# A change to a kernel

A Trainium2 kernel in Tile. Each change is traced through the code before it is run; then its result is given, and at the end why.

## The inputs

From the reference program:

~~~python
kernel_name = 'mk_seq_preln_d1_jaxref_r4_56402a'
_drawn_inputs = setup_inputs
def setup_inputs(seed: int=0):
    np.random.seed(seed)
    _w = jnp.asarray
    def _L0_attn_setup():
        import jax, jax.numpy as jnp
        import numpy as np
        EMBED_DIM = 512
        NUM_HEADS = 32
        HEAD_DIM = EMBED_DIM // NUM_HEADS
        BATCH = 2
        SEQ_LEN = 512
        key = jax.random.key(seed)
        ks = jax.random.split(key, 5)
        scale = 1.0 / np.sqrt(EMBED_DIM)
        x = jax.random.normal(ks[0], (BATCH, SEQ_LEN, EMBED_DIM), dtype=jnp.float32)
        Wq = jax.random.normal(ks[1], (EMBED_DIM, EMBED_DIM), dtype=jnp.float32) * scale
        Wk = jax.random.normal(ks[2], (EMBED_DIM, EMBED_DIM), dtype=jnp.float32) * scale
        Wv = jax.random.normal(ks[3], (EMBED_DIM, EMBED_DIM), dtype=jnp.float32) * scale
        Wo = jax.random.normal(ks[4], (EMBED_DIM, EMBED_DIM), dtype=jnp.float32) * scale
        return {'x': x, 'Wq': Wq, 'Wk': Wk, 'Wv': Wv, 'Wo': Wo}
    _L0_attn_in = _L0_attn_setup()
    def _L0_ffn_setup():
        import jax, jax.numpy as jnp
        import numpy as np
        HIDDEN = 512
        INTER = 1376
        LUT_SIZE = 16
        def _ghost_linear(x, idx, lut):
            w = lut[idx]
            return jnp.einsum('bsh,oh->bso', x, w)
        key = jax.random.key(seed)
        k_x, k_lut, k_g, k_u, k_d = jax.random.split(key, 5)
        x = jax.random.normal(k_x, (2, 1024, HIDDEN), dtype=jnp.float32)
        lut = jax.random.normal(k_lut, (LUT_SIZE,), dtype=jnp.float32) * 0.02
        gate_idx = jax.random.randint(k_g, (INTER, HIDDEN), 0, LUT_SIZE, dtype=jnp.int32)
        up_idx = jax.random.randint(k_u, (INTER, HIDDEN), 0, LUT_SIZE, dtype=jnp.int32)
        down_idx = jax.random.randint(k_d, (HIDDEN, INTER), 0, LUT_SIZE, dtype=jnp.int32)
        return {'x': x, 'lut': lut, 'gate_idx': gate_idx, 'up_idx': up_idx, 'down_idx': down_idx}
    _L0_ffn_in = _L0_ffn_setup()
    _d = {'L0_attn_x': _L0_attn_in['x'], 'L0_attn_Wq': _L0_attn_in['Wq'], 'L0_attn_Wk': _L0_attn_in['Wk'], 'L0_attn_Wv': _L0_attn_in['Wv'], 'L0_attn_Wo': _L0_attn_in['Wo'], 'L0_ffn_lut': _L0_ffn_in['lut'], 'L0_ffn_gate_idx': _L0_ffn_in['gate_idx'], 'L0_ffn_up_idx': _L0_ffn_in['up_idx'], 'L0_ffn_down_idx': _L0_ffn_in['down_idx']}
    _x0 = _d['L0_attn_x']
    _d['L0_attn_x'] = jax.random.normal(jax.random.fold_in(jax.random.key(seed), 1), (2, 2048, 512), dtype=_x0.dtype)
    del _x0
    return _d
def setup_inputs(seed=0):
    import zlib
    import numpy as np
    out = dict(_drawn_inputs(seed))
    spreads = {}
    factors = {}
    for name, (base, spread) in spreads.items():
        noise = np.random.default_rng([zlib.crc32(name.encode()), seed]).standard_normal(out[name].shape)
        drawn = base * np.exp(spread * noise) if base else spread * noise
        out[name] = jnp.asarray(drawn.astype(out[name].dtype))
    for name, factor in factors.items():
        out[name] = (out[name] * factor).astype(out[name].dtype)
    return out
~~~

## The kernel

This version passes the check below. Parts that the changes do not touch are left out, as marked.

~~~python
from contextlib import ExitStack
import concourse.bass as bass
import concourse.tile as tile
from concourse import mybir
from concourse._compat import with_exitstack
from concourse.masks import make_identity
F32 = mybir.dt.float32
BF16 = mybir.dt.bfloat16
I32 = mybir.dt.int32
I16 = mybir.dt.int16
AF = mybir.ActivationFunctionType
ALU = mybir.AluOpType
AX = mybir.AxisListType
ENG = mybir.EngineType
PSUM = bass.MemoryType.PSUM
DRAM = bass.MemoryType.DRAM
P = 128
H = 256
EPS = 1e-5
QK_SCALE = 0.25
@with_exitstack
def tile_attn_ffn(
# ... lines 23 to 34 left out
):
    nc = tc.nc
    B, S, E = x.shape
    KB = E // P
    NLUT = lut.shape[1]
    INTER = down_idx.shape[0]
    J = 4
    CH = J * P
    NCH = B * S // CH
    CPB = S // CH
    NBLK = NCH * J
    NPR = NCH // 2
    FT = [(f, min(P, INTER - f)) for f in range(0, INTER, P)]
    NFT = len(FT)
    NPAIR = NFT // 2
    assert E == 512 and NLUT == 16 and S % CH == 0 and NFT == 2 * NPAIR + 1
    assert B == 2 and NCH == 8
    Q = 32
    xr = x.rearrange("b s e -> (b s) e").rearrange("(c p j) e -> c p j e", p=P, j=J)
# ... lines 54 to 57 left out
    const = ctx.enter_context(tc.tile_pool(name="const", bufs=1))
    small = ctx.enter_context(tc.tile_pool(name="small", bufs=3))
    wdp = ctx.enter_context(tc.tile_pool(name="wdp", bufs=1))
    dram = ctx.enter_context(tc.tile_pool(name="dram", bufs=1, space=DRAM))
    ident = const.tile([P, P], F32, tag="ident", name="ident")
    lut_sb = const.tile([P, NLUT], F32, tag="lut", name="lut_sb")
    lut_x = const.tile([P, NLUT // 2], I32, tag="lutx", name="lut_x")
    eps_sb = const.tile([P, 1], F32, tag="eps", name="eps_sb")
    lut_i = lut_sb.bitcast(I32)
    wd = wdp.tile([P, NFT, E], F32, tag="wd", name="wd")
    nd = dram.tile([NCH, P, KB, J, P], F32, tag="nd", name="nd")
    xnd = dram.tile([NCH, P, KB, J, P], F32, tag="xnd", name="xnd")
    hd = dram.tile([NCH, NFT, P, CH], F32, tag="hd", name="hd")
    keep = tc.alloc_tile_pool(name="keep", bufs=1)
    def room(tag, name):
        return keep.tile([P, J, E], F32, tag=tag, name=name)
    wgu = tc.alloc_tile_pool(name="wgu", bufs=2)
    sums = tc.alloc_tile_pool(name="sums", bufs=10)
    gub = tc.alloc_tile_pool(name="gub", bufs=1, side="right")
    xnp = tc.alloc_tile_pool(name="xnp", bufs=1, side="right")
    def sub(dest, a, b):
        nc.vector.tensor_tensor(dest, a, b, ALU.subtract)
    def add(dest, a, b):
        nc.vector.tensor_tensor(dest, a, b, ALU.add)
    class Norm:
        def __init__(self, c, name, back=None):
            self.name, self.back = f"{name}{c}", back
            if back:
                self.std, self.mean = back.rstd, back.nmr
            self.rstd = const.tile([P, J], F32, tag=f"rstd_{self.name}", name=f"rstd_{self.name}")
            self.nmr = const.tile([P, J], F32, tag=f"nmr_{self.name}", name=f"nmr_{self.name}")
            self.minus, self.scale = -1.0, 1.0
        def stats(self, j, block):
            if j == 0:
                self.mv = small.tile([P, J, 2], F32, tag="mv", name=f"mv_{self.name}")
                self.r0 = small.tile([P, J], F32, tag="r0", name=f"r0_{self.name}")
                self.q = small.tile([P, J], F32, tag="q", name=f"q_{self.name}")
            st = small.tile([P, 6], F32, tag="st", name=f"st_{self.name}_{j}")
            nc.vector.bn_stats(st, block)
            nc.vector.bn_aggr(self.mv[:, j, :], st)
        def sums(self, j, total, block):
            if j == 0:
                self.mv = small.tile([P, J, 2], F32, tag="mv", name=f"mv_{self.name}")
                self.r0 = small.tile([P, J], F32, tag="r0", name=f"r0_{self.name}")
                self.q = small.tile([P, J], F32, tag="q", name=f"q_{self.name}")
            mean, var = self.mv[:, j, 0:1], self.mv[:, j, 1:2]
            junk = xnp.tile([P, E], BF16, tag="junk", name=f"junk_{self.name}_{j}", bufs=1)
            nc.scalar.mul(mean, total, -1.0 / E)
            nc.scalar.activation(junk, block, AF.Square, bias=mean, accum_out=var)
            self.minus, self.scale = 1.0, 1.0 / E
        def sqrt(self, a, b):
            nc.scalar.activation(self.r0[:, a:b], self.mv[:, a:b, 1], AF.Sqrt, bias=eps_sb, scale=self.scale)
        def first(self, block):
            self.xn = xnp.tile([P, KB, 2, P], F32, tag="xn", name=f"xn_{self.name}_0", bufs=2)
            x = block.rearrange("p (i e) -> p i e", i=KB)
            half = KB // 2
            self.rest(0, 1, lambda: nc.vector.tensor_scalar(
                self.xn[:, half:, 0, :], x[:, half:, :], self.mv[:, 0, 0:1], self.rstd[:, 0:1],
                ALU.subtract, ALU.mult,
            ))
            nc.scalar.activation(
                self.xn[:, :half, 0, :], x[:, :half, :], AF.Identity,
                bias=self.nmr[:, 0:1], scale=self.rstd[:, 0:1],
            )
        def rest(self, a, b, between=lambda: None):
            r0, q = self.r0[:, a:b], self.q[:, a:b]
            mean, var = self.mv[:, a:b, 0], self.mv[:, a:b, 1]
# ... lines 125 to 127 left out
            if self.scale != 1.0:
                nc.vector.tensor_scalar_mul(var, var, self.scale)
            stt(q, var, EPS, r0, ALU.add, ALU.mult)
            stt(q, q, -0.5, r0, ALU.mult, ALU.mult)
            stt(rstd, q, 1.5, r0, ALU.add, ALU.mult)
            between()
            stt(nmr, mean, self.minus, rstd, ALU.mult, ALU.mult)
            if self.back:
                nc.vector.reciprocal(self.std[:, a:b], rstd)
                nc.vector.tensor_scalar_mul(self.mean[:, a:b], mean, -self.minus)
        def pair(self, j, block, quarters=False):
            if j % 2 == 0:
                self.xn = xnp.tile([P, KB, 2, P], F32, tag="xn", name=f"xn_{self.name}_{j}", bufs=2)
            to = self.xn[:, :, j % 2, :]
            if quarters:
                to = to.rearrange("p i (m a) -> p m i a", a=Q)
                block = block.rearrange("p (m i a) -> p m i a", i=KB, a=Q)
            else:
                block = block.rearrange("p (i e) -> p i e", i=KB)
            self.normed(j, block, to)
            return self.xn
        def store(self, j, dest):
            if j % 2:
                nc.scalar.dma_start(dest[:, :, j - 1 : j + 1, :], self.xn)
        def undone(self, j, xn, to):
            nc.scalar.activation(
                to.rearrange("p (m i a) -> p i m a", i=KB, a=Q),
                xn.rearrange("p i (m a) -> p i m a", a=Q), AF.Identity,
                bias=self.mean[:, j : j + 1], scale=self.std[:, j : j + 1],
            )
        def normed(self, j, block, to):
            nc.scalar.activation(
                to, block, AF.Identity, bias=self.nmr[:, j : j + 1],
                scale=self.rstd[:, j : j + 1],
            )
    class Job:
        def __init__(self, name, rows, cols, load, dest, after, gate):
            self.name, self.rows, self.cols = name, rows, cols
            self.load, self.dest, self.after, self.gate = load, dest, after, gate
        def fetch(self, queue=nc.gpsimd):
            self.idx = gub.tile([P, 1024], I32, tag="idx", name=f"idx_{self.name}", bufs=2)[
                : self.rows, : self.cols
            ]
            self.load(queue, self.idx)
        def cast(self):
            self.b3 = self.bits("b3", 2)
            nc.scalar.copy(self.b3, self.idx)
        def bits(self, tag, bufs):
            t = gub.tile([P, 1024], I16, tag=tag, name=f"{tag}_{self.name}", bufs=bufs)
            return t[: self.rows, : self.cols]
        def ops(self):
            rows, f, idx, b3 = self.rows, self.cols / 1024, self.idx, self.b3
            vec = nc.vector
            w = self.dest()
            b1, b2 = self.bits("b1", 1), self.bits("b2", 1)
            vec.tensor_scalar(b1, b3, 2, None, ALU.bitwise_and)
            vec.tensor_scalar(b2, b3, 4, None, ALU.bitwise_and)
            yield 0.2 + 0.54 * f
            vec.tensor_scalar(idx, idx, 31, 31, ALU.logical_shift_left, ALU.arith_shift_right)
            yield 0.1 + 0.55 * f
            vec.tensor_scalar(b3, b3, 8, None, ALU.bitwise_and)
            yield 0.1 + 0.27 * f
            masks = [None, b1, b2, b3]
            def pick(level, at, dest):
                if level == 1:
                    k = at // 2
                    vec.tensor_scalar(
                        dest.bitcast(I32), idx, lut_x[:rows, k : k + 1],
                        lut_i[:rows, at : at + 1], ALU.bitwise_and, ALU.bitwise_xor,
                    )
                    yield 0.2 + 0.55 * f
                    return
                yield from pick(level - 1, at, dest)
                half = 1 << (level - 1)
                t = gub.tile(
                    [P, 1024], F32, tag="pick", name=f"{self.name}_{level}_{at}", bufs=3
                )[:rows, : self.cols]
                yield from pick(level - 1, at + half, t)
                vec.copy_predicated(dest, masks[level - 1], t)
                yield 0.1 + 1.17 * f
            yield from pick(4, 0, w)
            yield from self.after()
    gu = {}
    passed = [0]
    def gu_job(f):
        f0, rows = FT[f]
        n = KB * rows
        def load(queue, idx):
            queue.dma_start(idx[:, :n], gate_idx[:, KB * f0 : KB * f0 + n])
            queue.dma_start(idx[:, n:], up_idx[:, KB * f0 : KB * f0 + n])
        def dest():
            gu[f] = {
                "w": wgu.tile([P, 2, KB, P], F32, tag="w", name=f"w_{f}"),
                "s": wgu.tile([P, 3, 2, P], F32, tag="s", name=f"s_{f}"),
            }
            flat = gu[f]["w"].rearrange("p g k r -> p (g k r)")[:, : 2 * n]
            gu[f]["flat"] = flat
            return flat
        def after():
            flat = gu[f]["flat"].rearrange("p (g k r) -> p g k r", g=2, k=KB)
            a11, a12 = flat[:, 0, 0:2, :], flat[:, 0, 2:4, :]
            a21, a22 = flat[:, 1, 0:2, :], flat[:, 1, 2:4, :]
            s1, s2, s4 = (gu[f]["s"][:, q, :, :rows] for q in range(3))
            for op, d, u, v in (
                (add, s1, a21, a22), (sub, s2, s1, a11), (sub, a21, a11, a21), (sub, s4, a12, s2)
            ):
                op(d, u, v)
                yield 0.42
            gu[f].update(
                {"11": a11, "12": a12, "S3": a21, "22": a22, "S1": s1, "S2": s2, "S4": s4}
            )
        return Job(f"gu{f}", P, 2 * n, load, dest, after, lambda: f < 2 + passed[0])
    def down_job(i, n=1):
        f0, rows = FT[i]
        def load(queue, idx):
            queue.dma_start(
                idx.rearrange("p (o e) -> p o e", o=n),
                down_idx[f0 : f0 + n * rows, :].rearrange("(o p) e -> p o e", o=n),
            )
        def dest():
            return wd[:rows, i : i + n, :].rearrange("p o e -> p (o e)")
        return Job(f"wd{i}", rows, n * E, load, dest, lambda: iter(()), lambda: True)
    jobs = [gu_job(0), gu_job(1), down_job(0, 2), down_job(2, 2), down_job(4), gu_job(2)]
    for i in range(5, NFT):
        jobs += [gu_job(i - 2), down_job(i)]
    jobs += [gu_job(f) for f in range(NFT - 2, NFT)]
    def looked_up():
        for i, job in enumerate(jobs):
            while not job.gate():
                yield None
            if i == 0:
                job.cast()
            for k, cost in enumerate(job.ops()):
                yield cost
                if k == 9 and i + 1 < len(jobs):
                    jobs[i + 1].cast()
            if i + 2 < len(jobs):
                jobs[i + 2].fetch()
    lookup = looked_up()
    owed = [0.0]
    def pump(us):
        owed[0] = min(owed[0] + us, 2 * us + 1.0)
        while owed[0] > 0:
            cost = next(lookup, None)
            if cost is None:
                return
            owed[0] -= cost
# ... lines 275 to 279 left out
    for c in range(2, 4):
        nc.sync.dma_start(xc[c], xr[c])
    jobs[0].fetch(nc.sync)
    for c in range(4, NCH):
        nc.sync.dma_start(xc[c], xr[c])
    jobs[1].fetch(nc.sync)
    def load_weight(src, tag, name):
        t = room(tag, name)
        nc.sync.dma_start(t, src.rearrange("(k p) f -> p k f", p=P))
        return t
    nc.gpsimd.memset(eps_sb, EPS)
    make_identity(nc, ident)
    nc.scalar.activation(small.tile([P, 1], F32, tag="warm", name="warm"), eps_sb, AF.Sqrt)
    pps = tc.alloc_tile_pool(name="pps", bufs=1, space=PSUM)
    def bank(name):
        return pps.tile([P, E], F32, tag="ps", name=name, bufs=8)
# ... lines 296 to 304 left out
    STORED = 3
# ... lines 306 to 318 left out
    class Operand(dict):
        def __init__(self, name, todo):
            self.name, self.todo = name, [lambda op=op: op() for op in todo]
        def new(self, tag):
            self[tag] = sums.tile([P, 2, H], F32, tag="e", name=f"{tag}_{self.name}")
            return self[tag]
    def left(t, name, order=("S2", "S4", "S1")):
        a11, a21 = t[:, 0:2, :H], t[:, 0:2, H:]
        a12, a22 = t[:, 2:4, :H], t[:, 2:4, H:]
        def s3():
            for tag in order:
                o.new(tag)
            sub(a21, a11, a21)
            o.update({"11": a11, "12": a12, "22": a22, "S3": a21})
# ... lines 333 to 336 left out
        return o
    def right(t, name, order=("T2", "T4", "T1")):
        b11, b12 = t[:, 0:2, :H], t[:, 0:2, H:]
        b21, b22 = t[:, 2:4, :H], t[:, 2:4, H:]
        def t3():
            for tag in order:
                o.new(tag)
            sub(b12, b22, b12)
            o.update({"11": b11, "21": b21, "22": b22, "T3": b12})
# ... lines 346 to 351 left out
    def gram_out(b):
        gs[b] = room(f"sq{b}", f"g_{b}")
        for i in range(KB):
            nc.scalar.copy(gs[b][:, i, i * P :], gp[b][i][:, i * P :])
    def gram_mirror(b):
        g, copies = gs[b], []
        for m in range(1, KB):
            ps = bank(f"gt_{b}_{m}")
            for i in range(m):
                nc.tensor.transpose(
                    ps[:, i * P : (i + 1) * P], g[:, i, m * P : (m + 1) * P], ident
                )
            copies.append(lambda d=g[:, m, : m * P], u=ps[:, : m * P]: nc.scalar.copy(d, u))
        return copies
    def stats1(c, *js):
        for j in js:
            ln1[c].stats(j, xc[c][:, j, :])
# ... lines 369 to 382 left out
    def second(a):
        stats1(1, a, a + 1)
        ln1[1].sqrt(a, a + 2)
        ln1[1].rest(a, a + 2)
    second(0)
    lut_pairs = lut_i.rearrange("p (k two) -> p k two", two=2)
    ahead = []
    to_store = [divmod(k, J) for k in range(STORED * J)]
    def n_stored():
        c, j = to_store.pop(0)
        t = sums.tile([P, E], F32, tag="e", name=f"n_{c}_{j}")
        ln1[c].normed(j, xc[c][:, j, :], t)
        nc.scalar.dma_start(nd[c][:, :, j, :], t.rearrange("p (i e) -> p i e", i=KB))
    for c in range(1, NCH):
        for j in range(J):
            gram(c, j)
            if c in (CPB - 1, CPB + 1, CPB + 2):
                n_stored()
            if c == 1 and j == 0:
                second(2)
            if c + 1 < NCH and j < 2:
                for i in (2 * j, 2 * j + 1):
                    ln1[c + 1].stats(i, xc[c + 1][:, i, :])
            elif c + 1 < NCH and j == 2:
                ln1[c + 1].sqrt(0, J)
                pump(0.6)
                ln1[c + 1].rest(0, J)
                pump(0.6)
            elif ahead and c > STORED + 2:
                for op in ahead[:4]:
                    op()
                del ahead[:4]
            else:
                pump(1.9)
            if c == 1 and j == 2:
                nc.vector.tensor_tensor(
                    lut_x, lut_pairs[:, :, 0], lut_pairs[:, :, 1], ALU.bitwise_xor
                )
            if c == CPB and j == 1:
                gram_out(0)
            if c == CPB + 1 and j == 3:
                wk_sb = load_weight(wk, "a0", "wk_sb")
                wq_sb = load_weight(wq, "a1", "wq_sb")
                wk_ops = right(wk_sb, "wk")
                ahead += wk_ops.todo
            if c == CPB and j == 3:
                copies = gram_mirror(0)
            if c == CPB + 1 and j == 1:
                for copy in copies:
                    copy()
                g_ops = [left(gs[0], "g_0")]
                ahead += g_ops[0].todo
    class Square:
        def __init__(self, a, b, dest, name):
            self.a, self.b, self.name = a, b, name
            self.c11, self.c12 = dest[:, 0:2, :H], dest[:, 0:2, H:]
            self.c21, self.c22 = dest[:, 2:4, :H], dest[:, 2:4, H:]
        def mm(self, ps, a, b, first):
            for m in range(2):
                for k in range(2):
                    nc.tensor.matmul(
                        ps[:, m, :], self.a[a][:, k, m * P : (m + 1) * P], self.b[b][:, k, :],
                        start=first and m == k == 0, stop=k == 1,
                        skip_group_check=not (first and m == 0),
                    )
        def view(self, tag):
            return bank(f"{tag}_{self.name}").rearrange("p (m h) -> p m h", m=2)
        def a1(self):
            self.u = self.view("ea")
            self.mm(self.u, "11", "11", True)
            nc.scalar.copy(self.c11, self.u)
        def c1(self):
            self.v = self.view("ec")
            self.mm(self.v, "S3", "T3", True)
            nc.scalar.copy(self.c22, self.v)
        def a2(self):
            self.mm(self.u, "S2", "T2", False)
            nc.scalar.copy(self.c21, self.u)
        def b1(self):
            w = self.view("eb")
            self.mm(w, "12", "21", True)
            add(self.c11, w, self.c11)
        def c2(self):
            self.mm(self.v, "22", "T4", False)
            add(self.c21, self.v, self.c21)
        def a3(self):
            self.mm(self.u, "S1", "T1", False)
            add(self.c22, self.u, self.c22)
        def a4(self):
            self.mm(self.u, "S4", "22", False)
            nc.scalar.copy(self.c12, self.u)
    before = [None]
    def square(a, b, dest, name, beside, rate=(0.7,) * 7):
        u = Square(a, b, dest, name)
        last, before[0] = before[0], u
        stages = [u.a1, u.c1, last.a4 if last else lambda: None, u.a2, u.b1, u.c2, u.a3]
        for i, stage in enumerate(stages):
            stage()
            for op in beside.get(i, ()):
                op()
            pump(rate[i])
    class Softmax:
        def __init__(self, a, name):
            self.a, self.name = a, name
            def cols(tag):
                return small.tile([P, KB], F32, tag=tag, name=f"{tag}_{name}")
            self.mx, self.nb, self.sum, self.inv = (cols(t) for t in ("mx", "nb", "sum", "inv"))
        def exp(self, h):
            r = slice(2 * h, 2 * h + 2)
            nc.vector.reduce_max(self.mx[:, r], self.a[:, r, :], axis=AX.X)
            nc.vector.tensor_scalar_mul(self.nb[:, r], self.mx[:, r], -QK_SCALE)
            for m in range(2 * h, 2 * h + 2):
                nc.scalar.activation(
                    self.a[:, m, :], self.a[:, m, :], AF.Exp, bias=self.nb[:, m : m + 1],
                    scale=QK_SCALE, accum_out=self.sum[:, m : m + 1],
                )
        def end(self, h):
            r = slice(2 * h, 2 * h + 2)
            nc.vector.reciprocal(self.inv[:, r], self.sum[:, r])
            for m in range(2 * h, 2 * h + 2):
                nc.scalar.activation(
                    self.a[:, m, :], self.a[:, m, :], AF.Copy, scale=self.inv[:, m : m + 1]
                )
# ... lines 506 to 509 left out
    p1 = [room(f"a{2 + b}", f"p1_{b}") for b in range(B)]
# ... lines 511 to 539 left out
    t1 = [room(f"a{2 + b}", f"t1_{b}") for b in range(B)]
# ... lines 541 to 550 left out
    xb, xs = {}, {}
    def block(k):
        return xc[k // J][:, k % J, :]
    def reload(t, rows, queue):
        rows = rows.rearrange("(t b) i j e -> i b t (j e)", b=Q)
        t = t.rearrange("p t (j e) -> p t (j e)", e=P)
        for i in range(KB):
            queue.dma_start(t[i * Q : (i + 1) * Q], rows[i])
        return t.rearrange("p t (j m a) -> p j m t a", j=J, a=Q)
    def turn(to, t):
        nc.vector.transpose(to.rearrange("p m (t b) -> p m t b", b=Q), t)
    N_AT = ("a0", "a1", "a0", "a1", "a2", "a3", "a1", "a3")
    def n_load(c):
        nls[c] = reload(room(N_AT[c], f"nl_{c}"), nd[c], nc.sync)
    def n_turned(k):
        if k < NBLK:
            nTs[k] = sums.tile([P, KB, P], F32, tag="e", name=f"nT_{k}")
            turn(nTs[k], nls[k // J][:, k % J])
    def y_product(k):
        ys[k] = bank(f"y_{k}")
        m = m_sb[k // (J * CPB)]
        for i in range(KB):
            nc.tensor.matmul(
                ys[k], nTs[k][:, i, :], m[:, i, :], start=(i == 0), stop=(i == KB - 1)
            )
    def added(k):
        c, j = divmod(k, J)
        total = small.tile([P, 1], F32, tag="total", name=f"total_{k}")
        nc.vector.scalar_tensor_tensor(
            block(k), ys[k], 1.0, block(k), ALU.mult, ALU.add, accum_out=total
        )
        ln2[c].sums(j, total, block(k))
        if j == J - 1:
            ln2[c].sqrt(0, J)
    def f_normed(k):
        c, j = divmod(k, J)
        ln2[c].pair(j, block(k), quarters=True)
        ln2[c].store(j, xnd[c])
    def f_place(k):
        c, j = divmod(k, J)
        if j == 0:
            xb[c] = room(f"x{c - 1}" if c else "a0", f"xb_{c}")
        return xb[c][:, :, j * P : (j + 1) * P]
    def f_load(c):
        fls[c] = reload(room(f"x{c}", f"fl_{c}"), xnd[c], nc.gpsimd)
    def f_turned(k):
        turn(f_place(k), fls[k // J][:, k % J])
    def f_sums(p):
        r = {}
        def half(tag, h):
            if tag not in r:
                r[tag] = halves.get(tag)
                if r[tag] is None:
                    r[tag] = halves[tag] = room(tag, f"xT_{tag}")
            return r[tag][:, 2 * h : 2 * h + 2, :]
        t1, t2, t4 = (half(*at) for at in SUMS_AT[p])
# ... lines 607 to 618 left out
    SUMS_AT = [
# ... lines 620 to 624 left out
    LAG = 16
    def side(k):
        if k - 1 < NBLK:
            added(k - 1)
        if 0 <= k - LAG and k < NBLK:
            f_turned(k - LAG)
        if k % J == 1 and 0 <= (k - 5) // J < NCH:
            ln2[(k - 5) // J].rest(0, J)
        if 0 <= k - 6 < NBLK:
            f_normed(k - 6)
        if k % J == 3 and 0 <= (k - 11) // J < NCH:
            f_load((k - 11) // J)
        if 0 <= k - LAG - 2 * J < 4:
            next(f_pairs[0])
    f_pairs = {p: f_sums(p) for p in range(NPR)}
    m_sb = [room(f"sq{b}", f"m_{b}") for b in range(B)]
    square(wv_ops, t1_ops[0], m_sb[0], "m_0", {4: t1_ops[1].todo[:2], 5: t1_ops[1].todo[2:]})
    square(wv_ops, t1_ops[1], m_sb[1], "m_1", {
        0: [lambda: n_load(0)], 4: [lambda: n_turned(0)],
    })
    for k in range(NBLK):
# ... lines 646 to 648 left out
        if k == 0:
            before[0].a4()
            n_turned(1)
            n_load(1)
        else:
            if k % J == 3 and k // J + 2 < NCH:
                n_load(k // J + 2)
            side(k)
        pump(1.4 if k < LAG else 0.7)
    pps.release()
    sums.release()
    ffn = tc.alloc_tile_pool(name="ffn", bufs=1, reuse_waits="tile")
    fps = tc.alloc_tile_pool(name="fps", bufs=1, space=PSUM, reuse_waits="tile")
    def psum(tag, name):
        return fps.tile([P, E], F32, tag=tag, name=name, bufs=2)
    def mm(ps, pairs, first):
        for i, (lhsT, rhs) in enumerate(pairs):
            nc.tensor.matmul(
                ps, lhsT, rhs, start=first and i == 0, stop=i == len(pairs) - 1,
                skip_group_check=not first,
            )
    class GateUp:
        def __init__(self, f, p):
            self.f, self.p, self.rows = f, p, FT[f][1]
            self.name = f"{f}_{p}"
        def pairs(self, a, b):
            return [(gu[self.f][a][:, kk, :], xs[self.p][b][:, kk, :]) for kk in range(2)]
        def view(self, tag):
            return psum(tag, f"{tag}_g_{self.name}")[: self.rows, :]
        def temp(self, tag, bufs=1):
            t = ffn.tile([P, CH], F32, tag=tag, name=f"{tag}_{self.name}", bufs=bufs)
            return t[: self.rows, :]
        def store(self, h, c):
            nc.sync.dma_start(hd[c, self.f, : self.rows, :], h)
        def a1(self):
            self.a = self.view("a")
            mm(self.a, self.pairs("11", "11"), True)
            self.p1 = self.temp("p1")
            nc.scalar.copy(self.p1, self.a)
        def c1(self):
            self.c = self.view("c")
            mm(self.c, self.pairs("S3", "T3"), True)
            self.p7 = self.temp("p7")
            nc.scalar.copy(self.p7, self.c)
        def a2(self):
            mm(self.a, self.pairs("S2", "T2"), False)
            self.u2 = self.temp("u2")
            nc.scalar.copy(self.u2, self.a)
        def c2(self):
            mm(self.c, self.pairs("22", "T4"), False)
            self.c21 = self.temp("c21")
            add(self.c21, self.c, self.u2)
        def b(self):
            b = self.view("b")
            mm(b, self.pairs("12", "21"), True)
            self.h0 = self.temp("h0", 2)
            add(self.h0, b, self.p1)
            nc.scalar.activation(self.h0, self.h0, AF.Silu)
        def a3(self):
            mm(self.a, self.pairs("S1", "T1"), False)
            self.c22 = self.temp("c22")
            add(self.c22, self.a, self.p7)
        def first(self):
            nc.vector.tensor_tensor(self.h0, self.h0, self.c21, ALU.mult)
            self.store(self.h0, 2 * self.p)
        def a4(self):
            mm(self.a, self.pairs("S4", "22"), False)
            self.h1 = self.temp("h1", 2)
            nc.scalar.activation(self.h1, self.a, AF.Silu)
        def end(self):
            nc.vector.tensor_tensor(self.h1, self.h1, self.c22, ALU.mult)
            self.store(self.h1, 2 * self.p + 1)
    class Line:
        def __init__(self, between):
            self.last, self.between = None, between
        def run(self, u, final=False):
            u.a1()
            self.between()
            u.c1()
            self.between()
            last, self.last = self.last, u
            if last is not None:
                last.a4()
                self.between()
            u.a2()
            self.between()
            u.c2()
            if last is not None:
                last.end()
            self.between()
            one, two = (u.a3, u.b) if final else (u.b, u.a3)
            one()
            self.between()
            two()
            u.first()
            self.between()
        def flush(self):
            self.last.a4()
            self.last.end()
            self.last = None
    todo = []
    def between():
        if todo:
            todo.pop(0)()
        else:
            pump(1.0)
    def late(i, turned=(), pair=None):
        def ops():
            if i < 8:
                side(NBLK + i)
            for k in turned:
                f_turned(k)
            if pair is not None:
                next(f_pairs[pair])
        todo.append(ops)
    what = [dict(turned=[k]) for k in range(NBLK - LAG, 5 * J)] + [dict(pair=1)] * 4
    what += [dict(turned=[k]) for k in range(5 * J, 6 * J)] + [dict(pair=2)] * 4
    what += [dict(turned=[k]) for k in range(6 * J, NBLK - 2)]
    what += [dict(turned=[NBLK - 2, NBLK - 1])] + [dict(pair=3)] * 4
    for i, w in enumerate(what):
        late(i, **w)
    wd_ops = []
    hps = {}
    def down_sums(pool):
        ops = []
        for i in range(NPAIR):
            t = pool.tile([P, 3, H], F32, tag=f"t{i}", name=f"dT_{i}")
# ... lines 776 to 786 left out
    class Hidden:
        ROOMS = [("a0", "x0", "a1"), ("a2", "a3", "x3")]
        def __init__(self, c):
            self.c = c
            self.tiles = []
            for i in range(NPAIR):
                h = hps[c % 2].tile([P, 2, CH], F32, tag=f"h{i}", name=f"h_{c}_{i}")
                nc.sync.dma_start(h, hd[c, 2 * i : 2 * i + 2].rearrange("o p t -> p o t"))
                self.tiles.append(h)
        def rest_of(self):
            c, rows = self.c, FT[NFT - 1][1]
            self.hr = hps[c % 2].tile([P, CH], F32, tag="hr", name=f"hr_{c}")[:rows]
            nc.sync.dma_start(self.hr, hd[c, NFT - 1, :rows, :])
# ... lines 800 to 821 left out
    class Down:
        def __init__(self, h, jj):
            self.h, self.c, self.jj, self.name = h, h.c, jj, f"{h.c}_{jj}"
            self.r = []
            if h.c % 2 == 0 and jj == 0:
                for q in range(2):
                    rows_in[q] = room(f"x{1 + q}", f"r_{h.c}_{q}")
            if not normed_in:
                normed_in.append(room("sq0", "xn_back"))
            self.n = [normed_in[0][:, 2 * jj + i, :] for i in range(2)]
            self.n = [t.rearrange("p (i e) -> p i e", i=KB) for t in self.n]
            for i, j in enumerate((jj, 2 + jj)):
                nc.sync.dma_start(self.n[i], xnd[h.c][:, :, j, :])
                self.r.append(rows_in[h.c % 2][:, 2 * jj + i, :])
        def rows(self):
            for i, j in enumerate((self.jj, 2 + self.jj)):
                ln2[self.c].undone(j, self.n[i], self.r[i])
        def at(self, a):
            return a[:, self.jj * P : (self.jj + 1) * P]
        def pairs(self, a, b):
            return [(self.at(self.h.pairs[i][a]), wd_ops[i][b]) for i in range(NPAIR)]
        def rest(self, a, b):
            rows = FT[NFT - 1][1]
            w = wd[:rows, NFT - 1, :]
            return [(self.at(self.h.rest[a]), w[:, :H] if b == "1" else w[:, H:])]
        def view(self, tag):
            return psum(tag, f"{tag}_d_{self.name}")[:, :H]
        def temp(self, tag):
            return dtp.tile([P, H], F32, tag="dt", name=f"{tag}_d_{self.name}")
        def onto(self, r, e, v):
            q = self.r[r][:, e * H : (e + 1) * H]
            add(q, q, v)
        def store_half(self, e):
            o, r = outr[self.c][:, self.jj, :], self.r[0]
            if self.c < NCH - 1 or self.jj == 0:
                if e:
                    nc.sync.dma_start(o, r)
            else:
                nc.sync.dma_start(o[:, e * H : (e + 1) * H], r[:, e * H : (e + 1) * H])
        def a1(self):
            self.a = self.view("a")
            mm(self.a, self.pairs("11", "11"), True)
            p1 = self.temp("p1")
            nc.scalar.copy(p1, self.a)
            self.onto(0, 0, p1)
        def c1(self):
            self.cc = self.view("c")
            mm(self.cc, self.pairs("S3", "T3"), True)
            p7 = self.temp("p7")
            nc.scalar.copy(p7, self.cc)
            self.onto(1, 1, p7)
        def a2(self):
            mm(self.a, self.pairs("S2", "T2"), False)
            u2 = self.temp("u2")
            nc.scalar.copy(u2, self.a)
            self.onto(1, 0, u2)
        def c2(self):
            mm(self.cc, self.pairs("22", "T4") + self.rest("2", "1"), False)
            self.onto(1, 0, self.cc)
        def b(self):
            b = self.view("b")
            mm(b, self.pairs("12", "21") + self.rest("1", "1"), True)
            self.onto(0, 0, b)
            self.store_half(0)
        def a3(self):
            mm(self.a, self.pairs("S1", "T1") + self.rest("2", "2"), False)
            self.onto(1, 1, self.a)
            nc.sync.dma_start(outr[self.c][:, 2 + self.jj, :], self.r[1])
        def a4(self):
            mm(self.a, self.pairs("S4", "22") + self.rest("12", "2"), False)
            self.onto(0, 1, self.a)
            self.store_half(1)
        def first(self):
            pass
        def end(self):
            pass
    rows_in, normed_in = {}, []
    def by_two(ops):
        return [
            lambda v=ops[i : i + 2]: [op() for op in v] for i in range(0, len(ops), 2)
        ]
    units = [(0, 0), (1, 0), (0, 1), (0, 2), (0, 3), (1, 1), (1, 2), (1, 3)]
    units += [(f, p) for f in range(2, NFT) for p in range(NPR)]
    line = Line(between)
    for f, p in units:
        while "S4" not in gu[f]:
            next(lookup)
        assert p in xs
        if f == NFT - 1 and p == 0:
            assert not todo and next(lookup, None) is None
            xnp.release()
            gub.release()
            for name in ("hp0", "dT"):
                hps[name] = tc.alloc_tile_pool(
                    name=name, bufs=1, side="right", reuse_waits="tile"
                )
            hps[0] = hps["hp0"]
            h = Hidden(0)
            todo += by_two(down_sums(hps["dT"]))
        if f == NFT - 1 and p == 1:
            h.rest_of()
            todo += by_two(h.sums())
        if f == NFT - 1 and p == 3:
            units = [Down(h, 0)]
        line.run(GateUp(f, p), final=(f, p) == (NFT - 1, NPR - 1))
        if p == NPR - 1:
            passed[0] = f + 1
    for op in todo:
        op()
    todo.clear()
    dtp = hps["dt"] = None
    for c in range(NCH):
        nxt = None
        for jj in range(2):
            if c == 0 and jj == 0:
                units[0].rows()
                line.flush()
                ffn.release()
                wgu.release()
                hps[1] = tc.alloc_tile_pool(name="hp1", bufs=1, reuse_waits="tile")
                dtp = tc.alloc_tile_pool(name="dt", bufs=6, reuse_waits="tile")
            if jj == 0 and c + 1 < NCH:
                nxt = Hidden(c + 1)
                nxt.rest_of()
            u = units.pop(0)
            if jj == 0:
                units.append(Down(h, 1))
            elif nxt is not None:
                units.append(Down(nxt, 0))
                todo += by_two(nxt.sums())
            line.run(u, final=nxt is None and jj == 1)
            if units:
                units[0].rows()
        for op in todo:
            op()
        todo.clear()
        h = nxt
    line.flush()
    for pool in (dtp, hps[1], keep, hps["dT"], hps["hp0"]):
        pool.release()
    fps.release()
_ORDER = ["x", "wq", "wk", "wvT", "wo", "lut", "gate_idx", "up_idx", "down_idx"]
def _by_blocks(idx):
    import numpy as np
    blocks = []
    for f in range(0, idx.shape[0], P):
        b = idx[f : f + P]
        blocks.append(b.reshape(b.shape[0], -1, P).transpose(2, 1, 0).reshape(P, -1))
    return np.ascontiguousarray(np.concatenate(blocks, axis=1))
def kernel(**inputs):
# ... lines 972 to 988 left out
    for name in _ORDER:
        v = np.ascontiguousarray(given[name])
        arrays[f"in_{name}_dram"] = v
        args.append(
            nc.dram_tensor(
# ... lines 994 to 996 left out
    out = nc.dram_tensor("out_0_dram", a["L0_attn_x"].shape, F32, kind="ExternalOutput").ap()
# ... lines 998 to 1002 left out
~~~

## The check

Each version is built for the chip and then run in the instruction-level simulator with its race detector on. The run must end, and the outputs must be finite and agree with the reference within bounds. A version can fail by a data race, a semaphore race, a deadlock, NaN or inf, wrong values, a read of memory that it has not written, or a refusal by the build. The simulator fills memory that was never written with NaN and refuses most reads of bytes that still belong to an earlier tile. Tile gives a tile its slot at its first write; tiles of one tag take their slots in the order in which the code first writes them, while other ready work may be reordered; a deadlock over slots is found when the kernel is built. The race detector takes semaphore waits and drains, with what follows from them, as order. Queue order serves between TensorE's matmuls and transposes, except in the row-tile case below; on another engine it does not order a compute instruction's write after an earlier compute instruction's read, whatever the distance. It also counts as data races, when nothing orders them, two engines on one PSUM bank and 32-partition quadrant, reads included; two matmuls from different row tiles of one tiling mode into one bank and quadrant; and two Pool instructions in which different Q7 cores both read or both write the same 16 partitions, the cores being counted from each operand's start partition. A wait on an engine's compute instruction covers its earlier compute instructions. Most reads of SBUF or PSUM bytes last written under another tensor's name are refused, padding included.

## Change 1, to the kernel above

~~~diff
--- before.py
+++ after.py
@@ -71,7 +71,7 @@
     keep = tc.alloc_tile_pool(name="keep", bufs=1)
     def room(tag, name):
         return keep.tile([P, J, E], F32, tag=tag, name=name)
-    wgu = tc.alloc_tile_pool(name="wgu", bufs=2)
+    wgu = tc.alloc_tile_pool(name="wgu", bufs=1)
     sums = tc.alloc_tile_pool(name="sums", bufs=10)
     gub = tc.alloc_tile_pool(name="gub", bufs=1, side="right")
     xnp = tc.alloc_tile_pool(name="xnp", bufs=1, side="right")
@@ -165,7 +165,7 @@
             self.name, self.rows, self.cols = name, rows, cols
             self.load, self.dest, self.after, self.gate = load, dest, after, gate
         def fetch(self, queue=nc.gpsimd):
-            self.idx = gub.tile([P, 1024], I32, tag="idx", name=f"idx_{self.name}", bufs=2)[
+            self.idx = gub.tile([P, 512], I32, tag="idx", name=f"idx_{self.name}", bufs=2)[
                 : self.rows, : self.cols
             ]
             self.load(queue, self.idx)
@@ -173,7 +173,7 @@
             self.b3 = self.bits("b3", 2)
             nc.scalar.copy(self.b3, self.idx)
         def bits(self, tag, bufs):
-            t = gub.tile([P, 1024], I16, tag=tag, name=f"{tag}_{self.name}", bufs=bufs)
+            t = gub.tile([P, 512], I16, tag=tag, name=f"{tag}_{self.name}", bufs=bufs)
             return t[: self.rows, : self.cols]
         def ops(self):
             rows, f, idx, b3 = self.rows, self.cols / 1024, self.idx, self.b3
@@ -200,57 +200,83 @@
                 yield from pick(level - 1, at, dest)
                 half = 1 << (level - 1)
                 t = gub.tile(
-                    [P, 1024], F32, tag="pick", name=f"{self.name}_{level}_{at}", bufs=3
+                    [P, 512], F32, tag="pick", name=f"{self.name}_{level}_{at}", bufs=3
                 )[:rows, : self.cols]
                 yield from pick(level - 1, at + half, t)
                 vec.copy_predicated(dest, masks[level - 1], t)
                 yield 0.1 + 1.17 * f
             yield from pick(4, 0, w)
             yield from self.after()
-    gu = {}
+    gw, gu = {}, {}
+    l2a, l2b = {}, {}
     passed = [0]
-    def gu_job(f):
+    def gate_job(f):
         f0, rows = FT[f]
         n = KB * rows
         def load(queue, idx):
-            queue.dma_start(idx[:, :n], gate_idx[:, KB * f0 : KB * f0 + n])
-            queue.dma_start(idx[:, n:], up_idx[:, KB * f0 : KB * f0 + n])
+            queue.dma_start(idx, gate_idx[:, KB * f0 : KB * f0 + n])
         def dest():
-            gu[f] = {
-                "w": wgu.tile([P, 2, KB, P], F32, tag="w", name=f"w_{f}"),
-                "s": wgu.tile([P, 3, 2, P], F32, tag="s", name=f"s_{f}"),
-            }
-            flat = gu[f]["w"].rearrange("p g k r -> p (g k r)")[:, : 2 * n]
-            gu[f]["flat"] = flat
-            return flat
+            t = wgu.tile([P, KB, P], F32, tag="wg", name=f"wg_{f}", bufs=3)
+            gw[f] = t.rearrange("p k r -> p (k r)")[:, :n]
+            return gw[f]
         def after():
-            flat = gu[f]["flat"].rearrange("p (g k r) -> p g k r", g=2, k=KB)
-            a11, a12 = flat[:, 0, 0:2, :], flat[:, 0, 2:4, :]
-            a21, a22 = flat[:, 1, 0:2, :], flat[:, 1, 2:4, :]
-            s1, s2, s4 = (gu[f]["s"][:, q, :, :rows] for q in range(3))
-            for op, d, u, v in (
+            gw[f] = gw[f].rearrange("p (k r) -> p k r", k=KB)
+            if f % 2 and f > 1:
+                t = wgu.tile([P, 4, P], F32, tag="l", name=f"l_{f}", bufs=1)
+                a11, a12 = gw[f - 1][:, 2, :], gw[f - 1][:, 3, :]
+                a21, a22 = gw[f][:, 2, :], gw[f][:, 3, :]
+                s1, s2, s3, s4 = (t[:, q, :] for q in range(4))
+                for op, d, u, v in (
+                    (add, s1, a21, a22), (sub, s2, s1, a11), (sub, s3, a11, a21), (sub, s4, a12, s2)
+                ):
+                    op(d, u, v)
+                    yield 0.25
+                l2a[f // 2] = {"22": a22, "S1": s1, "S2": s2, "S3": s3, "S4": s4}
+        return Job(f"g{f}", P, n, load, dest, after, lambda: f < 3 + passed[0])
+    def up_job(f):
+        f0, rows = FT[f]
+        n = KB * rows
+        up = []
+        def load(queue, idx):
+            queue.dma_start(idx, up_idx[:, KB * f0 : KB * f0 + n])
+        def dest():
+            t = wgu.tile([P, KB, P], F32, tag="wu", name=f"wu_{f}", bufs=2)
+            up.append(t.rearrange("p k r -> p (k r)")[:, :n])
+            return up[0]
+        def after():
+            g, u = gw[f], up[0].rearrange("p (k r) -> p k r", k=KB)
+            t = wgu.tile([P, 3, 2, P], F32, tag="s", name=f"s_{f}", bufs=2)
+            a11, a12, a21, a22 = g[:, 0:2, :], g[:, 2:4, :], u[:, 0:2, :], u[:, 2:4, :]
+            s1, s2, s4 = (t[:, q, :, :rows] for q in range(3))
+            for op, d, v, w in (
                 (add, s1, a21, a22), (sub, s2, s1, a11), (sub, a21, a11, a21), (sub, s4, a12, s2)
             ):
-                op(d, u, v)
+                op(d, v, w)
                 yield 0.42
-            gu[f].update(
-                {"11": a11, "12": a12, "S3": a21, "22": a22, "S1": s1, "S2": s2, "S4": s4}
-            )
-        return Job(f"gu{f}", P, 2 * n, load, dest, after, lambda: f < 2 + passed[0])
-    def down_job(i, n=1):
+            gu[f] = {"11": a11, "12": a12, "S3": a21, "22": a22, "S1": s1, "S2": s2, "S4": s4}
+            if f == NFT - 1:
+                t = wgu.tile([P, 4, P], F32, tag="l", name=f"l_{f}", bufs=1)
+                both, minus = t[:, 0, :rows], t[:, 1, :rows]
+                add(both, a12[:, 0, :], a12[:, 1, :])
+                nc.vector.tensor_scalar_mul(minus, a12[:, 0, :], -1.0)
+                yield 0.42
+                gu[f]["both"], gu[f]["minus"] = both, minus
+        return Job(f"u{f}", P, n, load, dest, after, lambda: f < 2 + passed[0])
+    def down_job(i):
         f0, rows = FT[i]
-        def load(queue, idx):
-            queue.dma_start(
-                idx.rearrange("p (o e) -> p o e", o=n),
-                down_idx[f0 : f0 + n * rows, :].rearrange("(o p) e -> p o e", o=n),
-            )
-        def dest():
-            return wd[:rows, i : i + n, :].rearrange("p o e -> p (o e)")
-        return Job(f"wd{i}", rows, n * E, load, dest, lambda: iter(()), lambda: True)
-    jobs = [gu_job(0), gu_job(1), down_job(0, 2), down_job(2, 2), down_job(4), gu_job(2)]
-    for i in range(5, NFT):
-        jobs += [gu_job(i - 2), down_job(i)]
-    jobs += [gu_job(f) for f in range(NFT - 2, NFT)]
+        return Job(
+            f"wd{i}", rows, E, lambda queue, idx: queue.dma_start(idx, down_idx[f0 : f0 + rows, :]),
+            lambda: wd[:rows, i, :], lambda: iter(()), lambda: True,
+        )
+    jobs = [job(f) for f in range(2) for job in (gate_job, up_job)]
+    jobs += [down_job(i) for i in range(6)] + [gate_job(2)]
+    for f in range(2, NFT):
+        jobs.append(up_job(f))
+        if f + 1 < NFT:
+            jobs.append(gate_job(f + 1))
+        if 6 <= f + 3 < NFT:
+            jobs.append(down_job(f + 3))
+    assert len(jobs) == 3 * NFT
     def looked_up():
         for i, job in enumerate(jobs):
             while not job.gate():
@@ -660,17 +686,29 @@
     ffn = tc.alloc_tile_pool(name="ffn", bufs=1, reuse_waits="tile")
     fps = tc.alloc_tile_pool(name="fps", bufs=1, space=PSUM, reuse_waits="tile")
     def psum(tag, name):
-        return fps.tile([P, E], F32, tag=tag, name=name, bufs=2)
+        return fps.tile([P, E], F32, tag=tag, name=name, bufs=1 if tag in "xy" else 2)
+    def l2_sums(g):
+        x11, x21 = xb[4 * g][:, 2, :], xb[4 * g][:, 3, :]
+        x12, x22 = xb[4 * g + 2][:, 2, :], xb[4 * g + 2][:, 3, :]
+        t = x2p.tile([P, 3, CH], F32, tag=f"l{g}", name=f"l2b_{g}")
+        t1, t2, t4 = (t[:, q, :] for q in range(3))
+        l2b[g] = {"11": x11, "21": x21, "22": x22, "T1": t1, "T2": t2, "T3": x12, "T4": t4}
+        return [
+            lambda: sub(t1, x12, x11), lambda: sub(t2, x22, t1),
+            lambda: sub(x12, x22, x12), lambda: sub(t4, x21, t2),
+        ]
     def mm(ps, pairs, first):
         for i, (lhsT, rhs) in enumerate(pairs):
             nc.tensor.matmul(
                 ps, lhsT, rhs, start=first and i == 0, stop=i == len(pairs) - 1,
                 skip_group_check=not first,
             )
+    two = {}
     class GateUp:
         def __init__(self, f, p):
             self.f, self.p, self.rows = f, p, FT[f][1]
             self.name = f"{f}_{p}"
+            self.role = 2 * (f % 2) + p % 2 if 1 < f < NFT - 1 else None
         def pairs(self, a, b):
             return [(gu[self.f][a][:, kk, :], xs[self.p][b][:, kk, :]) for kk in range(2)]
         def view(self, tag):
@@ -696,20 +734,61 @@
             nc.scalar.copy(self.u2, self.a)
         def c2(self):
             mm(self.c, self.pairs("22", "T4"), False)
-            self.c21 = self.temp("c21")
-            add(self.c21, self.c, self.u2)
+            add(self.u2, self.c, self.u2)
+        def pair(self, a, b):
+            return [(l2a[self.f // 2][a], l2b[self.p // 2][b])]
+        def kept(self, tag):
+            return x2p.tile([P, CH], F32, tag=f"{tag}{self.p // 2}", name=f"{tag}_{self.name}")
+        def extra1(self):
+            if self.role == 1:
+                mm(two["x"], self.pair("S2", "T2"), False)
+                two["r6", self.p // 2] = r6 = self.kept("r6")
+                nc.scalar.copy(r6, two["x"])
+            elif self.role == 2:
+                two["y"] = self.view("y")
+                mm(two["y"], self.pair("S3", "T3"), True)
+                r5 = two["r5", self.p // 2]
+                add(r5, two["y"], r5)
+        def extra2(self):
+            if self.role == 1:
+                mm(two["x"], self.pair("S1", "T1"), False)
+                two["r5", self.p // 2] = r5 = self.kept("r5")
+                nc.scalar.copy(r5, two["x"])
         def b(self):
-            b = self.view("b")
-            mm(b, self.pairs("12", "21"), True)
-            self.h0 = self.temp("h0", 2)
-            add(self.h0, b, self.p1)
-            nc.scalar.activation(self.h0, self.h0, AF.Silu)
+            self.h0 = h0 = self.temp("h0", 2)
+            g = self.p // 2
+            if self.role is None:
+                b = self.view("b")
+                if self.f == NFT - 1 and self.p % 2:
+                    x22, t3 = l2b[g]["22"], l2b[g]["T3"]
+                    w = gu[self.f]
+                    mm(b, [(w["both"], x22), (w["minus"], t3)], True)
+                else:
+                    mm(b, self.pairs("12", "21"), True)
+                add(h0, b, self.p1)
+            elif self.role == 0:
+                two["x"] = self.view("x")
+                mm(two["x"], [(gw[self.f][:, 2, :], l2b[g]["11"])], True)
+                b = self.view("b")
+                mm(b, [(gw[self.f][:, 3, :], l2b[g]["21"])], True)
+                add(h0, two["x"], self.p1)
+                add(h0, b, h0)
+            elif self.role == 1:
+                mm(two["x"], self.pair("S4", "22"), False)
+                add(h0, two["x"], self.p1)
+            elif self.role == 2:
+                mm(two["y"], self.pair("22", "T4"), False)
+                add(h0, two["r6", g], self.p1)
+                add(h0, two["y"], h0)
+            else:
+                add(h0, two["r5", g], self.p1)
+            nc.scalar.activation(h0, h0, AF.Silu)
         def a3(self):
             mm(self.a, self.pairs("S1", "T1"), False)
             self.c22 = self.temp("c22")
             add(self.c22, self.a, self.p7)
         def first(self):
-            nc.vector.tensor_tensor(self.h0, self.h0, self.c21, ALU.mult)
+            nc.vector.tensor_tensor(self.h0, self.h0, self.u2, ALU.mult)
             self.store(self.h0, 2 * self.p)
         def a4(self):
             mm(self.a, self.pairs("S4", "22"), False)
@@ -726,12 +805,14 @@
             self.between()
             u.c1()
             self.between()
+            u.extra1()
             last, self.last = self.last, u
             if last is not None:
                 last.a4()
                 self.between()
             u.a2()
             self.between()
+            u.extra2()
             u.c2()
             if last is not None:
                 last.end()
@@ -893,6 +974,7 @@
             self.store_half(1)
         def first(self):
             pass
+        extra1 = extra2 = first
         def end(self):
             pass
     rows_in, normed_in = {}, []
@@ -904,12 +986,12 @@
     units += [(f, p) for f in range(2, NFT) for p in range(NPR)]
     line = Line(between)
     for f, p in units:
-        while "S4" not in gu[f]:
+        while f not in gu or 1 < f < NFT - 1 and p and f // 2 not in l2a:
             next(lookup)
         assert p in xs
         if f == NFT - 1 and p == 0:
             assert not todo and next(lookup, None) is None
-            xnp.release()
+            x2p.release()
             gub.release()
             for name in ("hp0", "dT"):
                 hps[name] = tc.alloc_tile_pool(
@@ -926,6 +1008,11 @@
         line.run(GateUp(f, p), final=(f, p) == (NFT - 1, NPR - 1))
         if p == NPR - 1:
             passed[0] = f + 1
+        if (f, p) == (1, 1):
+            xnp.release()
+            x2p = tc.alloc_tile_pool(name="x2p", bufs=1, side="right", reuse_waits="tile")
+        if f == 1 and p % 2:
+            todo += l2_sums(p // 2)
     for op in todo:
         op()
     todo.clear()
~~~

### Trace

1. Hunks in order.
- `wgu` default `bufs=1`; each tag now names its own count.
- `idx`, `b1`/`b2`/`b3` and `pick` shrink to 512 columns.
- `gu_job` splits into `gate_job` (`wg` ×3, `l` ×1) and `up_job` (`wu` ×2, `s` ×2, `l_10`). `down_job` takes one block, and the job list is new. `cols` falls from 1024 to 512.
- PSUM tags `x`, `y` get 1 buffer. `l2_sums` writes `l0`/`l1` in `x2p` and overwrites `xb[4g+2][:, 2, :]`.
- `GateUp` gains `role`, `extra1`, `extra2`, `r5`/`r6` and a new `b`; `c21` folds into `u2`.
- `Line.run` calls the extras; `Down` stubs them.
- New wait loop; `xnp` is released after unit (1,1), `x2p` at (10,0).

2. Job list. INTER 1376 gives NFT 11, last block 96 rows. The count is 4 + 6 + 1, plus 9 up jobs, 8 gate jobs and 5 down jobs (d6..d10), which is 33 = 3·NFT. Each job has at least 18 yields, so `k == 9` is reached. The widest `cols` is 512, which fits the new tiles.

3. Pacing of the first job. The unchanged line `f = self.cols / 1024` sets the yielded costs. Is `lut_x` written before its first reader is traced?
- The only printed writer is `tensor_tensor(lut_x, lut_pairs[:, :, 0], lut_pairs[:, :, 1], ALU.bitwise_xor)` under `if c == 1 and j == 2`. It stands after the two `pump(0.6)` calls of that trip.
- Trips (1,0) and (1,1) take the `j < 2` branch and do not pump. `second` has no pump.
- Old job `gu0`, f = 1, costs 0.74, 0.65, 0.37. First pump: 0.6 − 0.74 = −0.14. Second pump: 0.46 − 0.65 = −0.19. The lookup stops two steps short of `pick`, and `lut_x` is written next.
- New job `g0`, cols 512, f = 0.5, costs 0.47, 0.375, 0.235. First pump: 0.6 → 0.13 → −0.245. Second pump: 0.355 → 0.12, still above 0, so `next(lookup)` runs again.
- That call enters `pick(4, 0, w)`, descends to level 1 with `at = 0`, and traces `vec.tensor_scalar(dest.bitcast(I32), idx, lut_x[:rows, 0:1], lut_i[:rows, 0:1], bitwise_and, bitwise_xor)`.
- The xor that fills `lut_x` is traced only afterwards. The read has no earlier writer, and the write is ordered behind it as write-after-read.
- The lines before the gram loop are partly left out. An extra pump there would only move the read earlier.

Finding: column 0 of `lut_x` is read unwritten, on every schedule. It feeds `wg_0` wherever the index is 1.

4. PSUM. Tags a, b, c × 2 plus x and y × 1 make 8 banks of 512 fp32. The Trainium skill, "PSUM — Partial Sum Buffer", gives 8 banks of 2 KiB per partition, and states that a matmul without `first_mm` adds where the bit is set. Bank `x` opens with `start=True` in (2,0).b and is extended three times in (2,1). No other group shares it. It is last read in (2,1).b and reopened in (2,2).b. Bank `y` lives within one role-2 unit. Every new `add` has at most one PSUM input, which the same page requires.

5. Second-level algebra, for f = 2, 3 and g = 0. A is `gw[2][2], gw[2][3]; gw[3][2], gw[3][3]`. B is `xb[0][2], xb[2][2]; xb[0][3], xb[2][3]`.
- Role 0: x = P1, and h0 = p1 + P1 + a12·b21 = C11.
- Role 1: r6 = P1 + S2T2, r5 = r6 + S1T1, then + S4·b22 = C12.
- Role 2: r5 += S3T3 gives C22, and h0 = r6 + S3T3 + a22·(b21 − T2) gives C21.
- Role 3 takes r5.
- f = 10, odd p: (a0 + a1)·x22 − a0·(x22 − x12) = a0·x12 + a1·x22.

All five are right, given that `xs[p]["21"]` is `xb[2p][:, 2:4]`; `f_sums` is partly left out.

6. The in-place `sub(x12, x22, x12)`. For g = 0 it is queued after (1,1), the last plain reader of `xb[2][:, 2]`. For g = 1 it is queued after (1,3). From f = 2 on only the roles and the `minus` form read it. The four ops drain in the next unit's seven `between` calls, before (2,1) and (2,3) need them.

7. `xnp.release()` after (1,1). `todo` holds 4+4+4+4+6+1+4 = 27 entries. The six units give 41 `between` calls, so `f_normed` and `sums` are all traced by then. The right-side order is gub, xnp → gub, x2p → both released. After `x2p.release()` f = 10 reads only `xb` views, which closes this.

8. Slots.
- `wg_3` opens at passed ≥ 1, after the readers of `wg_0` in (0,3). `wg_5` opens at passed ≥ 3, after those of `wg_2`.
- `s_4` is first written 9.7 cost units into u4. The last read of `s_2`, (2,3).a4, is traced two `between` calls in.
- `l_5` comes 11.36 + 9.68 = 21.0 units after passed = 3. The last read of `l_3`, (3,2).extra1, comes at credit 18 at most, so the order is safe.
- `l_10` comes 9.6 units after passed = 9, which can be before (9,2).extra1 reads `l_9`. The write waits for the slot. Nothing in (9,2) reads it, and no later tile has tag `l`, so likely no cycle forms.
- `r5`/`r6` are read in f odd, before the next even f rewrites them.

9. End of lookup. `gu[10]` is set in the call that yields 0.42. The `next(lookup, None)` in the assert then sets `both` and `minus` and returns None, since u10 is the last job. If the pumps have already exhausted the generator, it also returns None. The wait loop cannot spin: g3 needs passed ≥ 1 and g5 needs passed ≥ 3, both met.

10. Space per partition.
- `wgu` 14 → 6+4+6+2 = 18 KiB; `gub` 28 → 14; `ffn` 18 → 16; `x2p` 20 against `xnp` 9.
- Attention phase −10 KiB, middle FFN phase −1 KiB, f = 10 phase +2 KiB.
- In the f = 10 phase `wgu` + `ffn` + right side is 18 + 16 + 37 = 71 KiB. The passing attention phase holds `wgu` + `sums` + `gub` + `xnp` = 14 + 20 + 28 + 9 = 71 KiB, so the old peak is not exceeded.
- `down_sums` is partly left out, and the full total cannot be formed.

11. Weighing. Steps 4 to 10 close, with the `l_10` slot wait and the tight space as the remaining small risks. Step 3 is certain on every schedule and is met early in the gram phase: halving `cols` lets the two `pump(0.6)` calls reach the first `pick` before `lut_x` is written. The version is expected to fail by a read of never-written memory. Wrong values in `wg_0` would be the later symptom if that read were let through.

Verdict before the run: it reads memory that it has not written, or goes out of bounds (chance of passing: 5 in 100).

### Result

The version read memory that it had not written, or went out of bounds.

~~~text
RuntimeError: Attempt to read data for sbuf tensor lut_x_70 (id: 8) accessed memory that's uninitialized
~~~

## Trying a fix

Step 3 found it: `lut_x_70` in the message is the tile `lut_x`, read by the first `pick` of `g0`, traced in the second `pump(0.6)` of trip (1,2). The xor must be traced before the first `pick`; the end of trip (1,1) provides that without touching the pacing.

~~~diff
--- before.py
+++ after.py
@@ -441,5 +441,5 @@
             else:
                 pump(1.9)
-            if c == 1 and j == 2:
+            if c == 1 and j == 1:
                 nc.vector.tensor_tensor(
                     lut_x, lut_pairs[:, :, 0], lut_pairs[:, :, 1], ALU.bitwise_xor
~~~

Trips (1,0) and (1,1) pump nothing, so all printed readers of `lut_x` now follow its write and depend on it. No tile, count or byte of space changes. The load of `lut_sb` is in left-out lines, likely before the loop. The message comes from the run, so the build already accepted the slots and the space. What remains is a fault that the early stop hid, in the new roles or the reused `xb` views, whose algebra checks out as printed. Chance of passing: 86 in 100.

The patched version passed the check.

The run confirms the patch within the simulator (the patched version was not run on a chip). It cures the fault: `lut_x` is now written before the first pump of the gram loop, by the same instruction, and the change keeps all its parts. No wait is added beyond the true dependence. The forecast's guess at left-out lines, that `lut_sb` is loaded before the loop, fits the pass. Just before `for c in range(1, NCH):` would be another place for the xor, if `lut_sb` is loaded by then (not run).

## Why change 1 failed

The rule comes from the code: Tile derives a dependence from the order in which accesses are traced, so a read traced ahead of the only write has nothing to wait for. Before the change only the credit, −0.14 and then −0.19 after the two pumps, kept `pick` behind the xor.

A chip would be harmed too (not run): where the index is 1, `wg_0` would get `lut[0]` xor stale bytes instead of `lut[1]`.

The trace in hindsight. Step 3 decided it, by the right cause; its credits recount correctly: 0.13, −0.245, 0.355, 0.12.

Step 3 rested partly on left-out lines before the gram loop; the message bears out that nothing there had written `lut_x`. Step 5 rested on the partly printed `f_sums`, and step 10 on `down_sums` with no full total. In step 8 the orders of `s_4`, `l_5` and `l_10` rested on counts of pump credit; those of `wg_3` and `wg_5` rested on the gates.

The trace named no second fault, and the run showed none. The patched version differs from the failing one in one condition, so in the simulator the remaining doubts are settled: the `l_10` slot wait forms no cycle, the space fits, and the outputs with the second-level algebra agree with the reference within bounds.

To carry over. When a change alters the size or yielded cost of jobs in a generator paced by a credit counter such as `pump`, rerun the credit arithmetic for the first calls. Check that every constant the generator reads, here `lut_x`, is written earlier in program order than the step now reached.
